# A change to a kernel

A Trainium2 kernel in raw Bass. Each change is traced through the code before it is run; then its result is given, and at the end why.

## The inputs

From the reference program:

~~~python
kernel_name = 'mk_hybrid_d2_jaxref_r8_b9fbe5'
~~~

The reference program's inputs, by name, type and shape:

~~~text
L0_attn_a_x: float32 [16, 256, 128]
L0_attn_a_ln_w: float32 [128]
L0_attn_a_ln_b: float32 [128]
L0_attn_a_w_qkv: float32 [128, 192]
L0_attn_a_w_out: float32 [64, 128]
L0_attn_b_Wg: float32 [128, 128]
L0_attn_b_Wc: float32 [128, 128]
L0_attn_b_w1: float32 [128, 128]
L0_attn_b_w2: float32 [128, 128]
L0_attn_b_w3: float32 [128, 128]
L0_attn_b_ln_w: float32 [128]
L0_attn_b_ffn_w: float32 [128]
L0_ffn_router_w: float32 [160, 128]
L0_ffn_expert_bias: float32 [160]
L0_ffn_w_gate: float32 [160, 64, 128]
L0_ffn_w_down: float32 [160, 128, 64]
L0_ffn_w_gate_shared: float32 [64, 128]
L0_ffn_w_down_shared: float32 [128, 64]
L1_attn_a_W_in: float32 [128, 512]
L1_attn_a_b_in: float32 [512]
L1_attn_a_conv_w: float32 [256, 1, 4]
L1_attn_a_conv_b: float32 [256]
L1_attn_a_A: float32 [256, 16]
L1_attn_a_C: float32 [256, 16]
L1_attn_a_Dp: float32 [256]
L1_attn_a_W_out: float32 [256, 128]
L1_attn_a_b_out: float32 [128]
L1_attn_b_wq: float32 [128, 128]
L1_attn_b_wk: float32 [128, 128]
L1_attn_b_wv: float32 [128, 128]
L1_attn_b_wo: float32 [128, 128]
L1_ffn_W_r: float32 [128, 128]
L1_ffn_W_k: float32 [128, 128]
L1_ffn_W_v: float32 [128, 128]
L1_ffn_mu_r: float32 [128]
L1_ffn_mu_k: float32 [128]
~~~

## The kernel

This version passes the check below. Parts that the changes do not touch are left out, as marked.

~~~python
from contextlib import ExitStack
import concourse.bass as bass
from concourse import mybir
F32 = mybir.dt.float32
BF16 = mybir.dt.bfloat16
I32 = mybir.dt.int32
ACT = mybir.ActivationFunctionType
ALU = mybir.AluOpType
AX = mybir.AxisListType
P = 128
D = 128
SEQ = 256
# ... lines 13 to 16 left out
STEPS = TILES // TPI
W = TPI * P
EPS = 1e-5
RMS_EPS = 1e-6
DH = 8
SPLIT = 6 * DH
HROWS = 64
NEG = -1.0e30
START = 2
class Signal:
    def __init__(self, nc, ctx, name, per=1, steps=STEPS, start=START):
        self.sem = ctx.enter_context(nc.semaphore(name))
        self.per, self.steps, self.start = per, steps, start
    def at(self, run, i, c=None):
        return i * self.per + (self.start + run * self.steps * self.per + (self.per if c is None else c))
# ... lines 32 to 36 left out
def program(nc, a):
    ctx = ExitStack()
    with ctx:
# ... lines 40 to 42 left out
        def signal(name, per=1, steps=STEPS, start=START):
            s = Signal(nc, ctx, name, per, steps, start)
            signals.append(s)
            return s
        def semaphore(name):
            return ctx.enter_context(nc.semaphore(name))
        psum = ctx.enter_context(nc.psum_tensor("psum", [P, 8, 512], F32))
# ... lines 50 to 67 left out
        def view(shape, dt=F32, at=None):
            n = 1
            for k in shape[1:]:
                n *= k
            words = n if dt in (F32, I32) else (n + 1) // 2
            o = used[0] if at is None else at
            used[0] = o + words
            assert used[0] <= ARENA, used[0]
            v = arena[0:shape[0], o:o + words]
            if dt != F32:
                v = v.bitcast(dt)
            if len(shape) > 2:
                names = [f"d{k}" for k in range(len(shape) - 1)]
                v = v.rearrange("p (" + " ".join(names) + ") -> p " + " ".join(names),
                                **{m: k for m, k in zip(names[1:], shape[2:])})
            return v
# ... lines 84 to 117 left out
        def stand(eng):
            eng.sem_inc(stood, 1)
        def inverse_deviations(pool, i, r, second=None):
            pool.wait_ge(f_mv.sem, f_mv.at(r, i))
            stand(pool)
            scale, offset = (1.0, EPS) if second is None else (1.0 + second, EPS * second)
            pool.tensor_scalar(rstd[:], mv[:, :, 1], scale, offset, ALU.mult, ALU.add).then_inc(f_rstd.sem, 1)
            pool.wait_ge(f_rstd.sem, f_rstd.at(r, i, 1))
            stand(pool)
            pool.tensor_tensor(rstd[:], rstd[:], minus_half[:, 0:TPI], ALU.pow).then_inc(f_rstd.sem, 1)
        def deviations(act, i, r, offset, second=0.0):
            act.wait_ge(f_mv.sem, f_mv.at(r, i))
            act.activation(rstd[:], mv[:, :, 1], ACT.Sqrt, scale=1.0 + second, bias=offset).then_inc(f_rstd.sem, 1)
# ... lines 131 to 138 left out
        QN = view([P, 2, TPI, 8, DH])
        R1 = view([P, 64, DH])
        HML = view([P, 64, 3, DH], BF16)
# ... lines 142 to 145 left out
        VP = view([P, 2, TPI, 8, 32])
        PR = view([P, 2, 4, 384])
# ... lines 148 to 164 left out
        a_av = signal("a_av", 4, start=START + 4)
# ... lines 166 to 169 left out
        def cos_vector(dve, layer):
# ... lines 171 to 173 left out
            def squares(s):
# ... lines 175 to 177 left out
                dve.tensor_reduce(SS, SQ.rearrange("p t (h d) -> p t h d", d=DH), AX.X, ALU.add).then_inc(a_ss.sem, 1)
            def normal(s):
# ... lines 180 to 183 left out
                for k in range(2):
                    dve.tensor_tensor(
                        QN[:, k], QKV[:, :, 64 * k:64 * k + 64].rearrange("p t (h d) -> p t h d", d=DH),
                        RN[:, :, 8 * k:8 * k + 8].unsqueeze(3).broadcast_to([P, TPI, 8, DH]), ALU.mult).then_inc(link.sem, link.one())
# ... lines 188 to 198 left out
            def divide(i):
                dve.wait_ge(a_av.sem, a_av.at(0, i))
# ... lines 201 to 229 left out
            with dve.Fori(1, STEPS // 2 - 2) as i2:
                for u in range(2):
                    step(i2 * 2 + u, u)
# ... lines 233 to 236 left out
        def psum_b16(bank):
            return psum[:, bank, :].bitcast(BF16).rearrange("p (c q) -> p c q", q=SEQ)
# ... lines 239 to 247 left out
        def cos_scalar(act, layer):
            def tokens(s):
                act.wait_ge(f_xt_ps.sem, f_xt_ps.at(layer, s))
                act.wait_ge(a_qkv_ps.sem, a_qkv_ps.before(0, s))
                act.activation(XT[:], psum[:, 0, :], ACT.Identity, scale=ln_w[:, 0:1], bias=ln_b[:, 0:1]).then_inc(f_xt.sem, 1)
# ... lines 253 to 271 left out
            def weigh(i, n):
                act.wait_ge(a_sc.sem, a_sc.at(0, i, n + 1))
                act.wait_ge(a_av.sem, a_av.at(0, i, n - 1))
                act.activation(PR[:, n % 2], psum[:, 4:8, 0:384], ACT.Exp, scale=8.0).then_inc(a_exp.sem, 1)
            def step(i, u, left=STEPS):
                weigh(i, 0)
                weigh(i, 1)
                if left >= 2:
                    tokens(i + 2)
                weigh(i, 2)
                if left >= 2:
                    projected(i + 2)
                if left >= 1:
                    rows(i + 1)
                weigh(i, 3)
                if left >= 1:
                    queries(i + 1, 1 - u)
                if left >= 2:
                    roots(i + 2)
            tokens(0)
            projected(0)
            roots(0)
            rows(0)
            queries(0, 0)
            tokens(1)
            projected(1)
            roots(1)
            with act.Fori(0, STEPS // 2 - 2) as i2:
                for u in range(2):
                    step(i2 * 2 + u, u)
            for i in range(STEPS - 4, STEPS):
                step(i, i % 2, left=STEPS - 1 - i)
        def cos_gpsimd(pool, layer):
            pool.memset(VP, 0.0).then_inc(constants, 1)
            pool.memset(Qs, 0.0).then_inc(constants, 1)
            pool.memset(Ks, 0.0).then_inc(constants, 1)
            pool.wait_ge(constants, 17)
            def norm(s):
                inverse_deviations(pool, s, layer, second=EPS)
            def values(s, u):
                pool.wait_ge(a_qkv.sem, a_qkv.at(0, s))
                pool.wait_ge(a_av.sem, a_av.before(0, s - 1))
                stand(pool)
                for n in range(4):
                    pool.tensor_copy(VP[:, u, :, n:8:4, DH * n:DH * n + DH],
                                     QKV[:, :, 128:192].rearrange("p t (h d) -> p t h d", d=DH)[:, :, n:8:4, :]).then_inc(a_vp.sem, 1)
            norm(0)
            values(0, 0)
            norm(1)
            values(1, 1)
            norm(2)
            with pool.Fori(0, STEPS // 2 - 2) as i2:
                for u in range(2):
                    norm(i2 * 2 + u + 3)
                    values(i2 * 2 + u + 2, u)
            norm(STEPS - 1)
            values(STEPS - 2, 0)
            values(STEPS - 1, 1)
        def rows_of(x, u, k):
            return x[:, :, DH * u:DH * (u + k)].rearrange("p n (k d) -> p n k d", d=DH)
        def query_rows(dve, parts, rows, n, done):
            for part, u, k in ((0, 0, 3), (1, 3, 2), (2, 5, 1)):
                dve.tensor_copy(rows_of(rows, u, k), parts[:, :, part, :].unsqueeze(2).broadcast_to([P, n, k, DH])).then_inc(done.sem, 1)
# ... lines 335 to 343 stand in the diff
        def head_of(n, r):
            return 4 * r + (n + r + 1) % 4
        def weigh_values(pe, n, vp, pr, between=None):
            for half in range(2):
                for kt in range(2):
                    if between is not None and half + kt:
                        between()
                    for r in range(4):
                        lo, hi = (0, 256) if kt == 0 else (128, 256)
                        mm = pe.matmul(psum[32 * r:32 * r + 32, 3, 256 * half + lo:256 * half + hi],
                                       ones4[:, head_of(n, r) % 4, :] if half else vp(kt, head_of(n, r)),
                                       pr[:, r, 0:256] if kt == 0 else pr[:, r, 256:384],
                                       start=(n == half == kt == 0), stop=(n == 3 and half == kt == 1),
                                       skip_group_check=True, tile_position=(0, 32 * r))
            return mm
        def cos_tensor(pe, layer):
            pe.wait_ge(constants, 17)
            def project(s):
                pe.wait_ge(f_xt.sem, f_xt.at(layer, s))
                pe.wait_ge(a_qt.sem, a_qt.before(0, s - 1))
                pe.wait_ge(a_kt.sem, a_kt.before(0, s - 1))
                for j in range(TPI):
                    mm = pe.matmul(psum[:, 1 + j // 2, 192 * (j % 2):192 * (j % 2) + 192], XT[:, P * j:P * j + P],
                                   w_qkv[:], start=True, stop=True, skip_group_check=True)
                mm.then_inc(a_qkv_ps.sem, 1)
            def transposes(s):
                pe.wait_ge(a_qrows.sem, a_qrows.at(0, s))
                pe.wait_ge(a_krows.sem, a_krows.at(0, s))
                for b in range(2):
                    for k, rows in ((0, Qs), (1, Ks)):
                        if b:
                            done = (a_qt, a_kt)[k]
                            pe.wait_ge(done.sem, done.at(0, s, 1))
                        for c in range(4):
                            for t in range(2):
                                h = (2 * b + t) * 8 + 2 * c
                                mm = pe.transpose(psum_b16(1 + k)[:, c, P * t:P * t + P],
                                                  rows[:, h:h + 2, :].rearrange("p h k -> p (h k)"), identb[:])
                        mm.then_inc(a_tr.sem, 1)
            def scores(i, u, n):
                if n == 0:
                    pe.wait_ge(a_qt.sem, a_qt.at(0, i))
                    pe.wait_ge(a_kt.sem, a_kt.at(0, i))
                pe.wait_ge(a_exp.sem, a_exp.at(0, i, n))
                for r in range(4):
                    b, h = head_of(n, r) // 8, head_of(n, r) % 8
                    c, lo = h // 2, HROWS * (h % 2)
                    head_scores(pe, 4 + r, KT[lo:lo + HROWS, u, b, c], QT[lo:lo + HROWS, u, b, c], SPLIT)
                for r in range(4):
                    mm = mask_scores(pe, 4 + r)
                mm.then_inc(a_sc.sem, 1)
            def values(i, u, n):
                pe.wait_ge(a_exp.sem, a_exp.at(0, i, n + 1))
                if n == 0:
                    pe.wait_ge(a_vp.sem, a_vp.at(0, i))
                    pe.wait_ge(a_ot.sem, a_ot.before(0, i))
                weigh_values(pe, n, lambda kt, h: VP[:, u, 2 * (h // 8) + kt, h % 8, :], PR[:, n % 2]).then_inc(a_av.sem, 1)
            def output(i):
                pe.wait_ge(a_ot.sem, a_ot.at(0, i))
                for b in range(2):
                    for t in range(2):
                        mm = pe.matmul(psum[:, 0, P * (2 * b + t):P * (2 * b + t) + P], OT[:, P * t:P * t + P],
                                       w_out[:, b, :], start=True, stop=True, skip_group_check=True)
                mm.then_inc(a_y.sem, 1)
            def step(i, u, first=False, left=STEPS):
                scores(i, u, 0)
                scores(i, u, 1)
                if not first:
                    output(i - 1)
                values(i, u, 0)
                scores(i, u, 2)
                if left >= 2:
                    pe.wait_ge(a_x.sem, a_x.before(0, i))
                    front_tensor(pe, i + 2, layer)
                values(i, u, 1)
                if left >= 2:
                    project(i + 2)
                scores(i, u, 3)
                values(i, u, 2)
                if left >= 1:
                    if left >= 2:
                        pe.wait_ge(a_qkv.sem, a_qkv.at(0, i + 2))
                    transposes(i + 1)
                values(i, u, 3)
            front_tensor(pe, 0, layer)
            project(0)
            pe.wait_ge(a_qkv.sem, a_qkv.at(0, 0))
            transposes(0)
            front_tensor(pe, 1, layer)
            pe.wait_ge(a_qt.sem, a_qt.at(0, 0))
            pe.wait_ge(a_kt.sem, a_kt.at(0, 0))
            project(1)
            step(0, 0, first=True)
            step(1, 1)
            with pe.Fori(1, STEPS // 2 - 2) as i2:
                for u in range(2):
                    step(i2 * 2 + u, u)
            for i in range(STEPS - 4, STEPS):
                step(i, i % 2, left=STEPS - 1 - i)
            output(STEPS - 1)
        def earlier(layer):
            return LAYERS[:layer].count(LAYERS[layer])
        def experts_before(layer):
            return LAYERS[:layer].count("moe") - 1
        def front_run(layer):
            return sum(k != "moe" for k in LAYERS[:layer])
        f_link = signal("f_link", 7)
        f_mv = signal("f_mv")
        f_rstd = signal("f_rstd", 2)
        f_xn = signal("f_xn", TPI)
        f_xt_ps = signal("f_xt_ps")
        f_xt = signal("f_xt")
        def front_stats(dve, i, r):
# ... lines 457 to 460 left out
            stand(dve)
# ... lines 462 to 518 left out
        def glru_vector(dve, i, run, ahead, between):
# ... lines 520 to 524 left out
            stand(dve)
# ... lines 526 to 528 left out
            between(0)
# ... lines 530 to 533 left out
            between(1)
# ... lines 535 to 538 left out
            between(2)
# ... lines 540 to 546 left out
        def glru_scalar(act, i):
# ... lines 548 to 550 left out
            act.activation(XT[:], psum[:, 0, :], ACT.Copy, scale=rms_w[:, 0:1]).then_inc(f_xt.sem, 1)
# ... lines 552 to 554 left out
            act.activation(KEEP, psum[:, 1, :], ACT.Sigmoid, scale=-1.0).then_inc(g_beta.sem, 1)
# ... lines 556 to 559 left out
            act.activation(RMS, psum[:, 3, :], ACT.Sqrt, bias=rms_eps[:, 0:1], scale=1.0 / D).then_inc(g_rms.sem, 1)
# ... lines 561 to 563 left out
        def glru_tensor(pe, i, between):
# ... lines 565 to 569 left out
            between(0)
            pe.wait_ge(g_sq.sem, g_sq.at(0, i))
            pe.matmul(psum[:, 3, :], ones[:], HSQ, start=True, stop=True).then_inc(g_ms.sem, 1)
            between(1)
# ... lines 574 to 577 left out
            between(2)
            pe.wait_ge(g_gate.sem, g_gate.at(0, i))
            for j in range(TPI):
                s = slice(P * j, P * j + P)
                pe.matmul(psum[:, 6, s], HX[:, s], ident[:], start=True, stop=False, skip_group_check=True)
                mm = pe.matmul(psum[:, 6, s], GATE[:, s], w2_t[:], start=False, stop=True, skip_group_check=True)
# ... lines 584 to 602 left out
        def ffn_vector(dve, layer):
# ... lines 604 to 606 left out
            def step(i, left=STEPS):
                last = left == 0
# ... lines 609 to 613 left out
                if not last:
# ... lines 615 to 636 left out
        def ffn_scalar(act, layer):
# ... lines 638 to 642 left out
            def previous(i):
                act.wait_ge(f_xt.sem, f_xt.at(r, i))
                act.wait_ge(h_rk.sem, h_rk.before(run, i))
                for m in range(2):
                    act.activation(MIX[:, m], XS[:, :, 0:SEQ], ACT.Copy, scale=one_minus_mu[:, m:m + 1]).then_inc(h_prev.sem, 1)
            def step(i, last):
# ... lines 649 to 652 left out
                if not last:
# ... lines 654 to 665 left out
        def ffn_tensor(pe, layer):
            r, run = front_run(layer), earlier(layer)
            def step(i, last):
# ... lines 669 to 675 left out
                if not last:
# ... lines 677 to 775 left out
        def mamba_scalar(act, layer):
# ... lines 777 to 794 left out
            def recur(g, first, last):
                for t in range(first, last):
# ... lines 797 to 819 left out
                    sp.dma_start(H16[:, HALF * g + s, :], H[STATE * s:STATE * s + STATE, g, :]).then_inc(m_gather, 16)
            spread(0)
            spread(1)
            collect(0)
            sp.wait_ge(m_gather, 16 * HALF)
            collect(1)
        def mamba_tensor(pe, layer):
            r = front_run(layer)
            with pe.Fori(0, STEPS) as i:
                front_tensor(pe, i, r)
                pe.wait_ge(f_xt.sem, f_xt.at(r, i))
                pe.wait_ge(m_xp.sem, m_xp.before(0, i))
                for e in range(2 * E2):
                    mm = pe.matmul(psum[:, 1 + e, :], w_in[:, e, :], XT[:], start=True, stop=True)
                mm.then_inc(m_in.sem, 1)
                pe.wait_ge(m_conv.sem, m_conv.at(0, i))
                pe.wait_ge(m_u.sem, m_u.before(0, i))
                for e in range(E2):
                    mm = pe.matmul(psum[0:STATE, 5, :], m_a[:, e, :], XCS[:, e].rearrange("p b q -> p (b q)"), start=(e == 0), stop=(e == E2 - 1))
                mm.then_inc(m_u_ps.sem, 1)
            def output(i):
                pe.wait_ge(m_ym.sem, m_ym.before(0, i))
                for e in range(E2):
                    mm = pe.matmul(psum[:, 1 + e, :], m_ct[:, e, :], H16[:, bass.ds(i * 2, 2), :].rearrange("p b q -> p (b q)"), start=True, stop=True)
                mm.then_inc(m_y_ps.sem, 1)
                pe.wait_ge(m_ym.sem, m_ym.at(0, i))
                pe.wait_ge(m_x.sem, m_x.before(0, i))
                for j in range(TPI):
                    s = slice(P * j, P * j + P)
                    for e in range(E2):
                        mm = pe.matmul(psum[:, 3, s], YM[:, e, s], m_wo[:, e, :], start=(e == 0), stop=(e == E2 - 1), skip_group_check=True)
                mm.then_inc(m_out.sem, 1)
            for g in range(2):
                pe.wait_ge(m_gather, 16 * HALF * (g + 1))
                with pe.Fori(g * STEPS // 2, (g + 1) * STEPS // 2) as i:
                    output(i)
        used[0] = 0
        NH = 16
        w_qkvt = weight("w_qkvt", [D, 3 * D])
        w_ot = weight("w_ot", [D, D])
        cos = weight("cos", [P, TPI, DH // 2])
        sin = weight("sin", [P, 2, TPI, DH // 2])
        MROW = SPLIT
        SCORE_K = SPLIT + 3
        QKV3 = view([P, 3, TPI, D])
        RT = view([P, 2, TPI, NH, DH])
        RU = view([P, 2, TPI, NH, DH])
        RL = view([P, 2 * TPI * NH, DH])
        RH = view([P, 2 * TPI * NH, 3, DH], BF16)
        QS2 = view([P, TPI * NH, HROWS], BF16)
        KS2 = view([P, TPI * NH, HROWS], BF16)
# ... lines 871 to 877 stand in the diff
        ML = view([P, TPI * NH])
        r_zero = semaphore("r_zero")
        r_link = signal("r_link", 10)
        r_qkv_ps = signal("r_qkv_ps", TPI)
        r_qkv = signal("r_qkv", TPI)
        r_split = signal("r_split")
        r_vp = signal("r_vp", 4)
        r_qrows = signal("r_qrows", 3)
        r_krows = signal("r_krows", 3)
        r_tr = signal("r_tr", 12)
        r_qt = signal("r_qt", 8, start=START + 8)
        r_kt = signal("r_kt", 4, start=START + 4)
        r_s1 = signal("r_s1", 2 * NH)
        r_max = signal("r_max", 4 * NH)
# ... lines 892 to 897 stand in the diff
        r_y = signal("r_y")
        r_x = signal("r_x")
        TURN_BANKS = (1, 2, 4, 5, 6, 7, 1, 2, 1, 2, 1, 2)
        def rope_vector(dve, layer):
            r = front_run(layer)
            def front(s):
                front_vector(dve, s, r)
            def turn(s):
                link = Order(r_link, 0, s)
                dve.wait_ge(r_qkv.sem, r_qkv.at(0, s))
                for k in range(2):
                    x = QKV3[:, k].rearrange("p t (h d) -> p t h d", d=DH // 2)
                    xh = QKV3[:, k].rearrange("p t (h u d) -> p t h u d", u=2, d=DH // 2)
                    c = cos[:].unsqueeze(2).broadcast_to([P, TPI, 2 * NH, DH // 2])
                    dve.tensor_tensor(RT[:, k].rearrange("p t h (u d) -> p t (h u) d", u=2), x, c, ALU.mult).then_inc(link.sem, link.one())
                    for h in range(2):
                        sn = sin[:, h].unsqueeze(2).broadcast_to([P, TPI, NH, DH // 2])
                        dve.tensor_tensor(RU[:, k, :, :, 4 * h:4 * h + 4], xh[:, :, :, 1 - h, :], sn, ALU.mult).then_inc(link.sem, link.one())
                dve.wait_ge(link.sem, link.so_far())
                dve.tensor_tensor(RT, RT, RU, ALU.add).then_inc(link.sem, link.one())
                dve.wait_ge(link.sem, link.so_far())
                split3(dve, link, RT.rearrange("p s t h d -> p (s t h) d"), RL, RH, r_split, r_krows, 0, s)
                dve.wait_ge(r_split.sem, r_split.at(0, s))
                dve.wait_ge(r_tr.sem, r_tr.before(0, s))
                query_rows(dve, RH[:, 0:TPI * NH], QS2, TPI * NH, r_qrows)
                link.close()
            def largest(s, heads):
                for m in heads:
                    b, h, bank = m // NH, m % NH, 1 + m % 2
                    dve.wait_ge(r_s1.sem, r_s1.at(0, s, m + 1))
                    dve.tensor_reduce(MX[:, 2 * b, h:h + 1], psum[:, bank, 0:128], AX.X, ALU.max, negate=True).then_inc(r_max.sem, 1)
                    dve.tensor_reduce(MX[:, 2 * b + 1, h:h + 1], psum[:, bank, 128:384], AX.X, ALU.max, negate=True).then_inc(r_max.sem, 1)
            def largest_rows(s):
                dve.wait_ge(r_max.sem, r_max.at(0, s))
                m = MX.rearrange("p t h -> p (t h)")
                dve.wait_ge(r_tr.sem, r_tr.at(0, s, 8))
                dve.tensor_copy(QS2[:, :, MROW], m).then_inc(r_mrows.sem, 1)
                dve.wait_ge(r_mrows.sem, r_mrows.at(0, s, 1))
                dve.tensor_tensor(ML, m, QS2[:, :, MROW], ALU.subtract).then_inc(r_mrows.sem, 1)
                dve.wait_ge(r_mrows.sem, r_mrows.at(0, s, 2))
                dve.tensor_copy(QS2[:, :, MROW + 1], ML).then_inc(r_mrows.sem, 1)
                dve.wait_ge(r_mrows.sem, r_mrows.at(0, s, 3))
                dve.tensor_tensor(ML, ML, QS2[:, :, MROW + 1], ALU.subtract).then_inc(r_mrows.sem, 1)
                dve.wait_ge(r_mrows.sem, r_mrows.at(0, s, 4))
                dve.tensor_copy(QS2[:, :, MROW + 2], ML).then_inc(r_mrows.sem, 1)
            def divide(i, b):
                dve.wait_ge(r_av.sem, r_av.at(0, i, 4 * b + 4))
                dve.wait_ge(r_ot.sem, r_ot.at(0, i, b))
                dve.reciprocal(REC2, psum[:, 3, 256:512]).then_inc(r_rec.sem, 1)
                dve.wait_ge(r_rec.sem, r_rec.at(0, i, b + 1))
                dve.wait_ge(r_y.sem, r_y.before(0, i))
                dve.tensor_tensor(OT2[:, b], psum[:, 3, 0:256], REC2, ALU.mult).then_inc(r_ot.sem, 1)
            def keys(s, u):
                for k in range(4):
                    dve.wait_ge(r_tr.sem, r_tr.at(0, s, 2 * k + 2))
                    dve.wait_ge(r_sc.sem, r_sc.before(0, s - 1))
                    dve.tensor_copy(KT2[:, u, k // 2, 4 * (k % 2):4 * (k % 2) + 4], psum_b16(TURN_BANKS[2 * k + 1])).then_inc(r_kt.sem, 1)
# ... lines 955 to 967 left out
                    largest_rows(i + 1)
                if left >= 2:
                    turn(i + 2)
                divide(i, 1)
                if left >= 2:
                    keys(i + 2, u)
                if left >= 3:
                    front(i + 3)
            front(0)
            turn(0)
            front(1)
            keys(0, 0)
            largest(0, range(2 * NH))
            largest_rows(0)
            turn(1)
            front(2)
            keys(1, 1)
            step(0, 0, first=True)
            step(1, 1)
            with dve.Fori(1, STEPS // 2 - 2) as i2:
                for u in range(2):
                    step(i2 * 2 + u, u)
            for i in range(STEPS - 4, STEPS):
                step(i, i % 2, left=STEPS - 1 - i)
            add(STEPS - 1)
            dve.wait_ge(r_x.sem, r_x.end(0))
        def rope_scalar(act, layer):
            r = front_run(layer)
            def tokens(s):
                act.wait_ge(f_xt_ps.sem, f_xt_ps.at(r, s))
                act.wait_ge(r_qkv_ps.sem, r_qkv_ps.before(0, s))
                act.activation(XT[:], psum[:, 0, :], ACT.Copy).then_inc(f_xt.sem, 1)
            def projected(s, j):
                act.wait_ge(r_qkv_ps.sem, r_qkv_ps.at(0, s, j + 1))
                if j == 0:
                    act.wait_ge(r_split.sem, r_split.before(0, s))
                    act.wait_ge(r_vp.sem, r_vp.before(0, s))
                act.activation(QKV3[:, :, j, :], psum[:, max(0, j - 1), 0:384].rearrange("p (s c) -> p s c", s=3), ACT.Copy).then_inc(r_qkv.sem, 1)
            def rows(s):
                act.wait_ge(r_split.sem, r_split.at(0, s))
                act.wait_ge(r_tr.sem, r_tr.before(0, s))
                key_rows(act, RH[:, TPI * NH:], KS2, r_krows)
            def transposed(s, u, k):
                act.wait_ge(r_tr.sem, r_tr.at(0, s, k + 1))
                if k < 8:
                    b, hh = k // 4, k // 2 % 2
                    act.wait_ge(r_sc.sem, r_sc.before(0, s - 1))
                else:
                    b, hh = (k - 8) // 2, k % 2
                    act.wait_ge(r_s1.sem, r_s1.at(0, s))
# ... lines 1018 to 1025 stand in the diff
                if left >= 2:
                    tokens(i + 2)
                weigh(i, 2)
                if left >= 2:
                    projected(i + 2, 0)
                weigh(i, 3)
                if left >= 2:
                    projected(i + 2, 1)
                weigh(i, 4)
                if left >= 2:
                    projected(i + 2, 2)
                    projected(i + 2, 3)
                weigh(i, 5)
                weigh(i, 6)
                if left >= 1:
                    transposed(i + 1, 1 - u, 8)
                    transposed(i + 1, 1 - u, 9)
                weigh(i, 7)
                if left >= 1:
                    transposed(i + 1, 1 - u, 10)
                    transposed(i + 1, 1 - u, 11)
                if left >= 2:
                    rows(i + 2)
                    for k in range(0, 8, 2):
                        transposed(i + 2, u, k)
            tokens(0)
            for j in range(TPI):
                projected(0, j)
            rows(0)
            for k in range(0, 8, 2):
                transposed(0, 0, k)
            tokens(1)
            for j in range(TPI):
                projected(1, j)
            for k in range(8, 12):
                transposed(0, 0, k)
            rows(1)
            for k in range(0, 8, 2):
                transposed(1, 1, k)
            with act.Fori(0, STEPS // 2 - 2) as i2:
                for u in range(2):
                    step(i2 * 2 + u, u)
            for i in range(STEPS - 4, STEPS):
                step(i, i % 2, left=STEPS - 1 - i)
        def rope_gpsimd(pool, layer):
            r = front_run(layer)
            pool.memset(VP2, 0.0).then_inc(r_zero, 1)
            pool.memset(QS2, 0.0).then_inc(r_zero, 1)
            pool.memset(KS2, 0.0).then_inc(r_zero, 1)
            pool.wait_ge(r_zero, 3)
            pool.memset(KS2[:, :, MROW:MROW + 3], 1.0).then_inc(r_zero, 1)
            pool.wait_ge(r_zero, 4)
            def norm(s):
                inverse_deviations(pool, s, r)
            def values(s, u):
                pool.wait_ge(r_qkv.sem, r_qkv.at(0, s))
                pool.wait_ge(r_av.sem, r_av.before(0, s - 1))
                stand(pool)
# ... lines 1084 to 1089 stand in the diff
            values(1, 1)
# ... lines 1091 to 1101 stand in the diff
            def project(s, j):
                if j == 0:
                    pe.wait_ge(f_xt.sem, f_xt.at(r, s))
                elif j == 1:
                    pe.wait_ge(r_qkv.sem, r_qkv.at(0, s, 1))
                else:
                    pe.wait_ge(r_max.sem, r_max.before(0, s))
                    pe.wait_ge(r_qt.sem, r_qt.at(0, s - 1, 4))
                    pe.wait_ge(r_kt.sem, r_kt.at(0, s - 1))
                pe.matmul(psum[:, max(0, j - 1), 0:384], XT[:, P * j:P * j + P], w_qkvt[:], start=True, stop=True, skip_group_check=True).then_inc(r_qkv_ps.sem, 1)
            def transposes(s, k):
                if k == 0:
                    pe.wait_ge(r_qrows.sem, r_qrows.at(0, s))
                    pe.wait_ge(r_krows.sem, r_krows.at(0, s))
                if k == 8:
                    pe.wait_ge(r_mrows.sem, r_mrows.at(0, s))
                if k == 2:
                    pe.wait_ge(r_exp.sem, r_exp.before(0, s - 1))
                elif k == 7:
                    pe.wait_ge(r_kt.sem, r_kt.at(0, s, 1))
                elif k in (0, 1) or k > 5:
                    pe.wait_ge(r_qt.sem, r_qt.at(0, s, {0: 0, 1: 0, 6: 1}.get(k, max(4, k - 5))))
                if k == 8:
                    pe.wait_ge(r_kt.sem, r_kt.at(0, s))
                b, hh, rows = (k // 4, k // 2 % 2, (QS2, KS2)[k % 2]) if k < 8 else ((k - 8) // 2, k % 2, QS2)
                for c in range(4):
                    for t in range(2):
                        h = (2 * b + t) * NH + 8 * hh + 2 * c
                        mm = pe.transpose(psum_b16(TURN_BANKS[k])[:, c, P * t:P * t + P],
                                          rows[:, h:h + 2, :].rearrange("p h k -> p (h k)"), identb[:])
                mm.then_inc(r_tr.sem, 1)
            def head(t, u, b, h):
                return t[HROWS * (h % 2):HROWS * (h % 2) + HROWS, u, b, h // 2]
            def largest(s, u, heads):
                for m in heads:
                    b, h, bank = m // NH, m % NH, 1 + m % 2
                    if m == 0:
                        pe.wait_ge(r_qt.sem, r_qt.at(0, s, 4))
                        pe.wait_ge(r_kt.sem, r_kt.at(0, s))
                    pe.wait_ge(r_max.sem, r_max.at(0, s, 2 * (m - 1)))
                    q, kk = head(QT2, u, b, h), head(KT2, u, b, h)
                    pe.matmul(psum[:, bank, 0:128], q[0:SPLIT, 0:128], kk[0:SPLIT, 0:128], start=True, stop=False, skip_group_check=True)
                    pe.matmul(psum[:, bank, 128:384], q[0:SPLIT, 128:256], kk[0:SPLIT, :], start=False, stop=False, skip_group_check=True)
                    v = psum[:, bank, 0:384].rearrange("p (a q) -> p a q", q=P)[:, 0:3:2, :]
                    pe.matmul(v, identb[:], mask_qk[:].unsqueeze(1).broadcast_to([P, 2, P]), start=False, stop=True, skip_group_check=True).then_inc(r_s1.sem, 1)
            def scores(i, u, g, between=None):
                b, n = g // 4, g % 4
                if g == 0:
                    pe.wait_ge(r_qt.sem, r_qt.at(0, i))
# ... lines 1151 to 1170 stand in the diff
                    mm = pe.matmul(psum[:, 0, P * j:P * j + P], OT2[:, j // 2, P * (j % 2):P * (j % 2) + P], w_ot[:],
                                   start=True, stop=True, skip_group_check=True)
                mm.then_inc(r_y.sem, 1)
            def step(i, u, first=False, left=STEPS):
                heads = iter(range(2 * NH))
                def one():
                    largest(i + 1, 1 - u, [next(heads)])
                if left >= 1:
# ... lines 1179 to 1188 stand in the diff
                        pe.wait_ge(r_x.sem, r_x.before(0, i))
                        pe.wait_ge(r_qkv.sem, r_qkv.before(0, i + 2))
                        front_tensor(pe, i + 2, r)
                    if g in (2, 3) and left >= 2:
                        project(i + 2, g - 2)
                    if g == 4 and left >= 2:
                        project(i + 2, 2)
                        project(i + 2, 3)
                    if g in (6, 7) and left >= 1:
                        for k in range(2):
                            transposes(i + 1, 8 + 2 * (g - 6) + k)
                    if between is not None:
                        one()
                    values(i, u, g, between)
                if left >= 2:
                    for k in range(8):
                        transposes(i + 2, k)
            front_tensor(pe, 0, r)
            for j in range(TPI):
                project(0, j)
            pe.wait_ge(r_qkv.sem, r_qkv.at(0, 0))
            for k in range(8):
                transposes(0, k)
            front_tensor(pe, 1, r)
            project(1, 0)
            project(1, 1)
            largest(0, 0, range(2 * NH))
            project(1, 2)
            project(1, 3)
            pe.wait_ge(r_qkv.sem, r_qkv.at(0, 1))
            for k in range(8, 12):
                transposes(0, k)
            for k in range(8):
                transposes(1, k)
            step(0, 0, first=True)
            step(1, 1)
            with pe.Fori(1, STEPS // 2 - 2) as i2:
                for u in range(2):
                    step(i2 * 2 + u, u)
            for i in range(STEPS - 4, STEPS):
                step(i, i % 2, left=STEPS - 1 - i)
            output(STEPS - 1)
        NE = 160
        TOPK = 8
        INTER = 64
        ROUTED_SCALE = 2.5
        HALVES = 2
        HTILES = TILES // HALVES
        HSTEPS = STEPS // HALVES
        GROUP = 4
# ... lines 1239 to 1335 left out
        def route_stats(dve, run, h):
# ... lines 1337 to 1341 left out
            stand(dve)
# ... lines 1343 to 1356 left out
        def route_vector(dve, run, i, last, between):
# ... lines 1358 to 1362 left out
            if not last:
# ... lines 1364 to 1369 left out
            stand(dve)
# ... lines 1371 to 1373 left out
            stand(dve)
# ... lines 1375 to 1389 left out
            stand(dve)
# ... lines 1391 to 1395 left out
            stand(dve)
# ... lines 1397 to 1400 left out
            between()
# ... lines 1402 to 1405 left out
        def route_half(dve, run, h, between):
            route_stats(dve, run, h)
            normalise(dve, run, HSTEPS * h)
            for i in range(HSTEPS * h, HSTEPS * h + HSTEPS):
                route_vector(dve, run, i, i == HSTEPS * h + HSTEPS - 1, lambda: between(i))
# ... lines 1411 to 1434 left out
        def place(dve, run, t):
# ... lines 1436 to 1441 left out
            stand(dve)
# ... lines 1443 to 1471 left out
        def summed(dve, t, run):
            dve.wait_ge(g_sum.sem, g_sum.at(run, t))
            stand(dve)
        def dispatch(pool, run, h):
            for t in range(HTILES * h, HTILES * h + HTILES):
                pool.wait_ge(e_xn.sem, e_xn.at(run, t // TPI))
                pool.wait_ge(s_idx.sem, s_idx.at(run, t // TPI))
                stand(pool)
# ... lines 1480 to 1482 left out
        def gather(pool, run, h):
            for p in range(UNROLL):
                pool.wait_ge(c_st[p].sem, c_st[p].end(HALVES * run + h))
            for t in range(HTILES * h, HTILES * h + HTILES):
                pool.wait_ge(g_sum.sem, g_sum.at(run, t - TPI))
                stand(pool)
# ... lines 1489 to 1546 left out
        def experts_sync(sp, run, h):
# ... lines 1548 to 1555 left out
            for p in range(UNROLL):
                if hr:
                    sp.wait_ge(c_y.sem, c_y.at(hr - 1, GSTEPS - 1, p + 1))
                stand(sp)
                weights_of(0, p)
            with sp.Fori(0, GSTEPS - 1) as g:
                for p in range(UNROLL):
                    sp.wait_ge(c_y.sem, c_y.at(hr, g, p + 1))
                    stand(sp)
                    weights_of(g + 1, p)
        LOGITS = (6, 2)
        def route_tensor(pe, run, h, between):
# ... lines 1568 to 1574 left out
            for i in range(HSTEPS * h, HSTEPS * h + HSTEPS):
                pe.wait_ge(e_xt.sem, e_xt.at(run, i))
                pe.wait_ge(e_logit.sem, e_logit.before(run, i))
                for j in range(TPI):
                    o = psum[:, LOGITS[j // 2], NE * (j % 2):NE * (j % 2) + NE]
                    mm = pe.matmul(o, EXT[:, P * j:P * j + P], router_t[:], start=True, stop=True, skip_group_check=True)
                mm.then_inc(e_lg.sem, 1)
                pe.wait_ge(e_he.sem, e_he.before(run, i))
                for j in range(TPI):
                    mm = pe.matmul(psum[:, 1, INTER * j:INTER * j + INTER], EXT[:, P * j:P * j + P], sh_gate[:], start=True, stop=True, skip_group_check=True)
# ... lines 1585 to 1589 left out
                stand(pe)
# ... lines 1591 to 1593 left out
                between(i)
                pe.wait_ge(e_ht.sem, e_ht.at(run, i))
                pe.wait_ge(e_x.sem, e_x.before(run, i))
                for j in range(TPI):
                    mm = pe.matmul(psum[:, 5, P * j:P * j + P], HT[:, P * j:P * j + P], sh_down[:], start=True, stop=True, skip_group_check=True)
                mm.then_inc(e_y.sem, 1)
        def count(pe, run, h):
# ... lines 1601 to 1605 left out
            pe.matmul(psum[:, 7, 0:NE], ident[:], FIRST, start=True, stop=True, skip_group_check=True)
            for q in range(GROUP):
                mm = pe.matmul(psum[0:1, 4, P * q:P * q + P], EXPERT_COL[:, q:q + 1], ident[:], start=True, stop=True, skip_group_check=True)
            mm.then_inc(o_row.sem, 1)
        def rank(pe, run, t):
            if t % HTILES:
                pe.wait_ge(s_slotm.sem, s_slotm.at(run, t - 1))
                pe.matmul(psum[:, 7, 0:NE], other_tokens[:], MASK[:, t - 1, :], start=False, stop=True, skip_group_check=True)
            pe.matmul(psum[:, 7, 0:NE], earlier_tokens[:], MASK[:, t, :], start=False, stop=True, skip_group_check=True).then_inc(s_a.sem, 1)
        def experts_tensor(pe, run, h):
# ... lines 1616 to 1622 left out
            def inner(g, p):
# ... lines 1624 to 1626 left out
                for q in range(GROUP):
                    o, lo = P * (q // 2), INTER * (q % 2)
                    mm = pe.matmul(psum[lo:lo + INTER, 2 + 5 * (p % 2), o:o + P], EWB[:, p, q, 0:INTER], XSBT[:, p, P * q:P * q + P],
                                   start=True, stop=True, skip_group_check=True, tile_position=(0, lo))
                mm.then_inc(c_h.sem, 1)
            def results(g, p):
                pe.wait_ge(c_he.sem, c_he.at(hr, g, p + 1))
                pe.wait_ge(c_ysb.sem, c_ysb.at(hr, g, p - 1))
                for q in range(GROUP):
                    c, lo = P * (q // 2), INTER * (q % 2)
                    mm = pe.matmul(psum[:, 3 + 2 * (p % 2) + q % 2, c:c + P], HEB[lo:lo + INTER, p % 2, c:c + P],
                                   EWB[lo:lo + INTER, p, q, INTER:EW], start=True, stop=True, skip_group_check=True, tile_position=(lo, 0))
# ... lines 1639 to 1835 left out
        def _(pool):
# ... lines 1837 to 1839 left out
            for n in range(4):
                pool.memset(ones4[:, n, DH * n:DH * n + DH], 1.0).then_inc(constants, 1)
# ... lines 1842 to 1874 left out
def layout(inputs):
# ... lines 1876 to 1920 left out
    order = np.concatenate([np.arange(0, DH, 2), np.arange(1, DH, 2)])
    rows = (np.arange(D // DH)[:, None] * DH + order[None]).reshape(-1)
    out["w_qkvt"] = contiguous(np.concatenate([w("wq")[rows], w("wk")[rows], w("wv")], 0).T)
    out["w_ot"] = contiguous(w("wo").T)
    powers = np.arange(0, DH, 2, dtype=np.float32) / np.float32(DH)
# ... lines 1926 to 1948 left out
~~~

## The check

Each version is built for the chip and then run in the instruction-level simulator with its race detector on. The run must end, and the outputs must be finite and agree with the reference within bounds. A version can fail by a data race, a semaphore race, a deadlock, NaN or inf, wrong values, a read of memory that it has not written, or a refusal by the build. The simulator fills memory that was never written with NaN and refuses most reads of bytes that still belong to an earlier tile.

## Change 1, to the kernel above

~~~diff
--- before.py
+++ after.py
@@ -335,9 +335,9 @@
         def key_rows(act, parts, rows, done):
             for u, k in ((0, 3), (3, 2), (5, 1)):
                 act.activation(rows_of(rows, u, k), parts[:, :, 0:k, :], ACT.Copy).then_inc(done.sem, 1)
-        def head_scores(pe, bank, kt, qt, k):
-            pe.matmul(psum[:, bank, 0:256], kt[0:k, 0:128], qt[0:k, :], start=True, stop=False, skip_group_check=True)
-            pe.matmul(psum[:, bank, 256:384], kt[0:k, 128:256], qt[0:k, 128:256], start=False, stop=False, skip_group_check=True)
+        def head_scores(pe, bank, kt, qt, k, last=False):
+            pe.matmul(psum[:, bank, 0:256], kt[0:k, 0:128], qt[0:k, :], start=True, stop=last, skip_group_check=True)
+            return pe.matmul(psum[:, bank, 256:384], kt[0:k, 128:256], qt[0:k, 128:256], start=last, stop=last, skip_group_check=True)
         def mask_scores(pe, bank):
             v = psum[:, bank, :].rearrange("p (a q) -> p a q", q=256)[:, :, 0:128]
             return pe.matmul(v, identb[:], mask_kq[:].unsqueeze(1).broadcast_to([P, 2, P]), start=False, stop=True, skip_group_check=True)
@@ -871,7 +871,8 @@
         QT2 = view([P, 2, 2, NH // 2, SEQ], BF16)
         KT2 = view([P, 2, 2, NH // 2, SEQ], BF16)
         VP2 = view([P, 2, TPI, NH, 32])
-        PR2 = view([P, 2, 4, 384])
+        PARTS = 4
+        PR2 = view([P, PARTS, 4, 384])
         REC2 = view([P, SEQ])
         OT2 = view([P, 2, SEQ])
         MX = view([P, TPI, NH])
@@ -892,6 +893,7 @@
         r_mrows = signal("r_mrows", 5)
         r_sc = signal("r_sc", 8, start=START + 8)
         r_exp = signal("r_exp", 8, start=START + 8)
+        r_sel = signal("r_sel", 8)
         r_av = signal("r_av", 8, start=START + 8)
         r_rec = signal("r_rec", 2)
         r_ot = signal("r_ot", 2)
@@ -1018,8 +1020,8 @@
                 act.activation(QT2[:, u, b, 4 * hh:4 * hh + 4], psum_b16(TURN_BANKS[k]), ACT.Copy).then_inc(r_qt.sem, 1)
             def weigh(i, g):
                 act.wait_ge(r_sc.sem, r_sc.at(0, i, g + 1))
-                act.wait_ge(r_av.sem, r_av.at(0, i, g - 1))
-                act.activation(PR2[:, g % 2], psum[:, 4:8, 0:384], ACT.Exp, scale=DH ** -0.5).then_inc(r_exp.sem, 1)
+                act.wait_ge(r_av.sem, r_av.at(0, i, g - PARTS + 1))
+                act.activation(PR2[:, g % PARTS], psum[:, 4:8, 0:384], ACT.Exp, scale=DH ** -0.5).then_inc(r_exp.sem, 1)
             def step(i, u, left=STEPS):
                 weigh(i, 0)
                 weigh(i, 1)
@@ -1084,6 +1086,13 @@
                 for n in range(4):
                     pool.tensor_copy(VP2[:, u, :, n:NH:4, DH * n:DH * n + DH],
                                      QKV3[:, 2].rearrange("p t (h d) -> p t h d", d=DH)[:, :, n:NH:4, :]).then_inc(r_vp.sem, 1)
+            def causal(i):
+                for g in range(8):
+                    pool.wait_ge(r_exp.sem, r_exp.at(0, i, g + 1))
+                    stand(pool)
+                    diagonal = PR2[:, g % PARTS, :, 0:P]
+                    pool.affine_select(diagonal, diagonal, [[0, 4], [1, P]], ALU.is_ge, 0.0, base=0,
+                                       channel_multiplier=-1).then_inc(r_sel.sem, 1)
             norm(0)
             values(0, 0)
             norm(1)
@@ -1091,11 +1100,16 @@
             norm(2)
             with pool.Fori(0, STEPS // 2 - 2) as i2:
                 for u in range(2):
+                    causal(i2 * 2 + u)
                     norm(i2 * 2 + u + 3)
                     values(i2 * 2 + u + 2, u)
+            causal(STEPS - 4)
             norm(STEPS - 1)
             values(STEPS - 2, 0)
+            causal(STEPS - 3)
             values(STEPS - 1, 1)
+            causal(STEPS - 2)
+            causal(STEPS - 1)
         def rope_tensor(pe, layer):
             r = front_run(layer)
             pe.wait_ge(r_zero, 4)
@@ -1151,20 +1165,19 @@
                     pe.wait_ge(r_kt.sem, r_kt.at(0, i))
                 pe.wait_ge(r_exp.sem, r_exp.at(0, i, g))
                 for rr in range(4):
-                    head_scores(pe, 4 + rr, head(KT2, u, b, head_of(n, rr)), head(QT2, u, b, head_of(n, rr)), SCORE_K)
+                    mm = head_scores(pe, 4 + rr, head(KT2, u, b, head_of(n, rr)), head(QT2, u, b, head_of(n, rr)), SCORE_K, last=True)
+                    if rr == 3:
+                        mm.then_inc(r_sc.sem, 1)
                     if between is not None:
                         between()
-                for rr in range(4):
-                    mm = mask_scores(pe, 4 + rr)
-                mm.then_inc(r_sc.sem, 1)
             def values(i, u, g, between=None):
                 b, n = g // 4, g % 4
-                pe.wait_ge(r_exp.sem, r_exp.at(0, i, g + 1))
+                pe.wait_ge(r_sel.sem, r_sel.at(0, i, g + 1))
                 if g == 0:
                     pe.wait_ge(r_vp.sem, r_vp.at(0, i))
                 if n == 0:
                     pe.wait_ge(r_ot.sem, r_ot.at(0, i, b))
-                weigh_values(pe, n, lambda kt, h: VP2[:, u, 2 * b + kt, h, :], PR2[:, g % 2], between).then_inc(r_av.sem, 1)
+                weigh_values(pe, n, lambda kt, h: VP2[:, u, 2 * b + kt, h, :], PR2[:, g % PARTS], between).then_inc(r_av.sem, 1)
             def output(i):
                 pe.wait_ge(r_ot.sem, r_ot.at(0, i))
                 for j in range(TPI):
@@ -1179,10 +1192,12 @@
                     pe.wait_ge(r_qt.sem, r_qt.at(0, i + 1, 3))
                     pe.wait_ge(r_kt.sem, r_kt.at(0, i + 1, 3))
                 scores(i, u, 0)
+                some = one if left >= 1 else None
+                scores(i, u, 1, some)
                 for g in range(8):
                     between = one if g < 4 and left >= 1 else None
-                    if g < 7:
-                        scores(i, u, g + 1, between)
+                    if g < 6:
+                        scores(i, u, g + 2, some if g < 3 else None)
                     if g == 0 and not first:
                         output(i - 1)
                     if g == 1 and left >= 2:
~~~

### Trace

1. The hunks in order.
 - `head_scores` gains `last=False`. It sets `stop` on the first matmul and `start`/`stop` on the second, and now returns the second. It touches PSUM banks 4 to 7, columns 0:384.
 - `PR2` grows from 2 to `PARTS = 4` slots of [4, 384] F32.
 - `r_sel` is a new signal, 8 per step, default start 2.
 - `weigh` waits for `r_av` at `g - PARTS + 1` and writes slot `g % PARTS`.
 - `causal` is new on the pool. It waits `r_exp`, runs `affine_select` in place on `PR2[:, g % PARTS, :, 0:P]`, and increments `r_sel`.
 - The pool's main loop and tail gain the `causal` calls.
 - `scores` passes `last=True`, increments `r_sc` on the matmul of `rr == 3`, and drops `mask_scores`.
 - `values` waits `r_sel` instead of `r_exp` and reads slot `g % PARTS`.
 - PE `step` runs scores two groups ahead and moves the `between` calls.

2. PSUM flags. With `last=True` the matmul on 0:256 has `start=True, stop=True`, and so has the one on 256:384. Does the second start damage the first result? The Trainium skill says a first-flag matmul clears the written-bits of the whole bank in the quadrants it writes, not the data. Nothing accumulates into columns 0:256 afterwards, because `mask_scores` is gone from this path. The data stands. The other caller, in the cos layer, keeps `last=False`, which gives the old flags True/False then False/False, and its mask follows. That path is unchanged.

3. The `r_sc` increment. It is attached to the second matmul of `rr == 3`, the last one writing bank 7. The skill's tensor engine page states that matmuls start and complete in program order, so banks 4 to 6 are complete too. The `between()` matmuls after it write banks 1 and 2, which `weigh` does not read. No conflict here.

4. Reuse of banks 4:8. `scores(i, u, g)` waits `r_exp.at(0, i, g)`, which is 8i + 10 + g, so exponentials 0..g-1 are done. For i = 0, g = 0 that is 10, the start value; for g = 2 it is 12, after `weigh(0, 1)`. `weigh(0, 1)` needs `r_sc` at 12, from `scores(0, u, 1)`, issued earlier on PE. The early issue costs nothing but a wait.

5. Reuse of `PR2` slots. `weigh(i, 4)` writes slot 0 and waits `r_av.at(0, i, 1)`, that is `values(i, 0)` finished. `weigh(i, 0)` waits count -3, which is 8i + 7 above the start of 10 and stands for 5 groups of step i-1, so group 4 of step i-1, the last user of slot 0, is done. `values` itself waits `r_sel`, after the select, so the select precedes the overwrite as well. At g = 7, slot 3, the wait is count 4, covering `values(i, 3)`. Slots close.

6. The chain ACT to pool to PE. `pool.wait_ge(r_exp.sem, r_exp.at(0, i, g + 1))` precedes each select, and `values` waits `r_sel.at(0, i, g + 1)` = 8i + 2 + g + 1. Above the start value of 2, the only increments are the pool's, in order g = 0..7, steps 0 to STEPS-1: the loop covers 0..STEPS-5 and the tail adds STEPS-4, -3, -2, -1. Eight per step, matching `signal("r_sel", 8)`. The columns 128:384 that PE reads directly from ACT are ordered through the same chain. The in-place select reads and writes partition by partition, so no other Q7 core's output is read.

7. Operand legality. The select's operand is SBUF F32, [128, 4, 128], with the pattern `[[0, 4], [1, P]]`: counts 4 and 128 agree with the view. GpSimd does not touch PSUM here. `PR2` grows by 2·4·384 words, 12 KiB per partition; `ARENA` is in left-out lines, so the total cannot be formed.

8. Pool progress. In trip i the pool does `causal(i)`, `norm(i + 3)`, `values(i + 2, u)`. Could `norm(i + 3)` now be late for something that step i needs? DVE `front(i + 3)` comes after `divide(i, 1)`, which waits all 8 `r_av` of step i, hence all of `causal(i)`. `values(i + 2)` waits `r_qkv.at(0, i + 2)`, made by ACT in step i before `weigh(i, 5)`, and `r_av` of step i. ACT's `projected(i + 3, 0)` waits for its `r_vp` in step i + 1, and PE first reads its product at step i + 2. In the tail, `values(STEPS - 1, 1)` after `causal(STEPS - 3)` needs the projection of step STEPS-3. No cycle there.

9. Head count in PE `step`. `heads` holds 32. With `left >= 1`: `scores(1, some)` uses 4; g = 0, 1, 2 pass `some` to `scores(g + 2)`, 12 more; `one()` for g < 4 gives 4; `values` with `between` gives 3 each, 12. The sum is 32, all heads, none twice. In the last step `some` is None.

10. Order of `output(i - 1)` against the heads. Previously heads 0..3 were issued before it; now `scores(1)` and `scores(2)` issue heads 0..7 first. Head 7 waits `r_max.at(0, i + 1, 12)`, heads 0..5 reduced by DVE. Whether DVE reduces that many before waiting for `r_y` of i - 1 lies in lines 955 to 967, which are left out. This stays open and is not counted as a fault.

11. What the mask covered. The removed `mask_scores` used `psum[:, bank, :].rearrange("p (a q) -> p a q", q=256)[:, :, 0:128]`: with a = 0, 1 that is columns 0:128 and 256:384. Both are diagonal blocks: 0:128 is keys 0..127 against queries 0..127, and 256:384 is `kt[0:k, 128:256]` against `qt[0:k, 128:256]`, keys and queries 128..255. Columns 128:256, keys 0..127 against queries 128..255, need no mask.

12. What the select covers. `diagonal = PR2[:, g % PARTS, :, 0:P]` is columns 0:128 of each of four heads. The condition -p + q >= 0 keeps query >= key and fills 0.0 otherwise, which is right for that block. Does anything mask 256:384? `weigh` exponentiates `psum[:, 4:8, 0:384]` as it stands. `weigh_values` then takes `pr[:, r, 256:384]` for `kt == 1`, both for values and for the `ones4` sums. No printed line zeroes entries with key > query there. The row rows MROW.. of `QS2` subtract a per-query maximum only; they are not a mask per key.

13. Size of the effect. For query 128, keys 129..255 should contribute nothing; now 127 future keys enter numerator and denominator. Only query 255 is free of it. So queries 128..254 of every sequence and head attend to the future. The exponent for such keys is (score - causal maximum)·8^-0.5, which may be positive; overflow to inf would need a difference near 250 in raw score, so finite but wrong values are the likelier form.

14. Weighing. The missing select on columns 256:384 occurs on every schedule and alters half the rows of the rope layer. The possible wait cycle of step 10 rests on unseen lines, and the space sum is likewise unseen, so both rank below. Forecast: the version runs to its end and its outputs disagree with the reference.

Verdict before the run: it gives wrong values (chance of passing: 3 in 100).

### Result

The version deadlocked.

~~~text
DeadlockException: Deadlock detected!
simulate(): machine quiescent with 52 timeline(s) still parked — deadlock:
  core 0 I-17075: parked on SemWait { wait: SyncWait { sync_type: semaphore, id: 185, ant_name: Some("r_exp"), wait_mode: sem_ge_reg, wait_value: None, wait_reg: Some("Pool_tmp_17072") }, receive_overhead_ns: 8 }
  core 0 I-1732: parked on SemWait { wait: SyncWait { sync_type: semaphore, id: 106, ant_name: Some("phase_done"), wait_mode: sem_ge_imm, wait_value: Some(20), wait_reg: None }, receive_overhead_ns: 0 }
  core 0 I-21201: parked on SemWait { wait: SyncWait { sync_type: semaphore, id: 185, ant_name: Some("r_exp"), wait_mode: sem_ge_imm, wait_value: Some(13), wait_reg: None }, receive_overhead_ns: 29 }
~~~

## Trying a fix

The printed part names 3 of 52 parked waits. `r_exp` >= 13 fits PE's `scores(0, 0, 3)` (10 + 3), which needs `weigh(0, 2)`. ACT reaches that only after `tokens(2)`, which needs `front_tensor(pe, 2, r)`; PE issues that behind `scores(0, 0, 3)`. The register wait is the pool's in `causal`; `phase_done` is likely a consequence. The line `scores(i, u, g + 2, ...)` closes the cycle. Groups 4, 5, 6 repeat it with `projected`. ACT must perform each job one `weigh` later; moving PE's scores back would lose the lead. `output(i - 1)` now follows eight heads instead of four, a likely cycle with left-out vector lines, so it returns behind group 1. Step 12's unmasked columns 256:384 need a second select, with `r_sel` counting both.

~~~diff
--- before.py
+++ after.py
@@ -894,5 +894,5 @@
         r_sc = signal("r_sc", 8, start=START + 8)
         r_exp = signal("r_exp", 8, start=START + 8)
-        r_sel = signal("r_sel", 8)
+        r_sel = signal("r_sel", 16)
         r_av = signal("r_av", 8, start=START + 8)
         r_rec = signal("r_rec", 2)
@@ -1026,17 +1026,17 @@
                 weigh(i, 0)
                 weigh(i, 1)
+                weigh(i, 2)
                 if left >= 2:
                     tokens(i + 2)
-                weigh(i, 2)
+                weigh(i, 3)
                 if left >= 2:
                     projected(i + 2, 0)
-                weigh(i, 3)
+                weigh(i, 4)
                 if left >= 2:
                     projected(i + 2, 1)
-                weigh(i, 4)
+                weigh(i, 5)
                 if left >= 2:
                     projected(i + 2, 2)
                     projected(i + 2, 3)
-                weigh(i, 5)
                 weigh(i, 6)
                 if left >= 1:
@@ -1091,7 +1091,8 @@
                     pool.wait_ge(r_exp.sem, r_exp.at(0, i, g + 1))
                     stand(pool)
-                    diagonal = PR2[:, g % PARTS, :, 0:P]
-                    pool.affine_select(diagonal, diagonal, [[0, 4], [1, P]], ALU.is_ge, 0.0, base=0,
-                                       channel_multiplier=-1).then_inc(r_sel.sem, 1)
+                    for lo in (0, 2 * P):
+                        diagonal = PR2[:, g % PARTS, :, lo:lo + P]
+                        pool.affine_select(diagonal, diagonal, [[0, 4], [1, P]], ALU.is_ge, 0.0, base=0,
+                                           channel_multiplier=-1).then_inc(r_sel.sem, 1)
             norm(0)
             values(0, 0)
@@ -1173,5 +1174,5 @@
             def values(i, u, g, between=None):
                 b, n = g // 4, g % 4
-                pe.wait_ge(r_sel.sem, r_sel.at(0, i, g + 1))
+                pe.wait_ge(r_sel.sem, r_sel.at(0, i, 2 * g + 2))
                 if g == 0:
                     pe.wait_ge(r_vp.sem, r_vp.at(0, i))
@@ -1195,10 +1196,10 @@
                 some = one if left >= 1 else None
                 scores(i, u, 1, some)
+                if not first:
+                    output(i - 1)
                 for g in range(8):
                     between = one if g < 4 and left >= 1 else None
                     if g < 6:
                         scores(i, u, g + 2, some if g < 3 else None)
-                    if g == 0 and not first:
-                        output(i - 1)
                     if g == 1 and left >= 2:
                         pe.wait_ge(r_x.sem, r_x.before(0, i))
~~~

ACT now needs front work only after `weigh(i, 2)`, and projections 0, 1 and 2 with 3 after `weigh` 3, 4 and 5, so PE's scores 3 to 6 no longer wait behind their own successors. Two selects per group give 16 increments per step, and `values` waits for 2g + 2 of them, covering both diagonal blocks. The remaining risks are the left-out vector order and the race detector's view of the in-place selects. A pass is more likely than not. Chance of passing: 77 in 100.

The patched version passed the check.

The pass confirms that the whole patch suffices. It is no chip run, and no run tested a hunk alone. The ACT reordering cures the deadlock by the code. "ACT must perform each job one `weigh` later" was too strong: issuing `front_tensor` and each `project` on PE ahead of the scores of the same trip would break the printed cycle too, which no run tried. The second select restores the mask, whose absence no run showed as wrong values. Moving `output(i - 1)` rests on a guess at left-out vector lines; it gives up issuing `scores(i, u, 2)` ahead of that wait. The two-group lead stays.

## Why change 1 failed

The rule comes from the code: on an engine that works in order, no wait may depend on work queued behind it. Before the change, PE's trip 1 issued `scores(2)`, which needed `r_exp` at 12 in step 0. `weigh(0, 0)` and `weigh(0, 1)` supply that ahead of `tokens(2)`.

A chip would hang too: the skill pages make ScalarE strict FIFO and complete TensorE matmuls in program order.

The trace in hindsight. Step 4 went wrong. It evaluated the wait for g = 0 and g = 2 (10 and 12) and closed with "The early issue costs nothing but a wait." It never tried g = 3, nor looked at what precedes `weigh(i, 2)` on ACT. Step 8 looked for cycles only through the pool. Step 14's "runs to its end" followed from both.

Step 5's "8i + 7 above the start of 10" should be the absolute value 8i + 7; its conclusion holds.

The mask finding of steps 11 to 13 is sound by the code, but the first run stopped earlier, so its effect was not run. Step 10's concern is not what the printed `r_exp` waits show; the patched version moves `output(i - 1)`, so its pass does not settle it.

To carry over. When one engine's work is issued a group earlier, recompute each moved wait for every trip and find its producer in the other engine's queue. Then check that nothing ahead of that producer needs work the first engine issues after the moved wait.
